# A change to a kernel

A Trainium2 kernel in raw Bass. Each change is traced through the code before it is run; then its result is given, and at the end why.

## The inputs

From the reference program:

~~~python
kernel_name = 'mk_sandwich_d2_jaxref_r8_cc8d99'
~~~

The reference program's inputs, by name, type and shape:

~~~text
L0_attn_hidden_states: float32 [2, 512, 512]
L0_attn_Wq: float32 [4096, 512]
L0_attn_Wk: float32 [1024, 512]
L0_attn_Wv: float32 [1024, 512]
L0_attn_Wo: float32 [512, 4096]
L0_ffn_lora_A: float32 [8, 16, 512]
L0_ffn_lora_B: float32 [8, 512, 16]
L0_ffn_W: float32 [512, 512]
L0_ffn_bias: float32 [512]
L0_ffn_lora_weights: float32 [8]
L1_attn_Wq: float32 [512, 4096]
L1_attn_bq: float32 [4096]
L1_attn_Wk: float32 [512, 4096]
L1_attn_bk: float32 [4096]
L1_attn_Wv: float32 [512, 4096]
L1_attn_bv: float32 [4096]
L1_attn_Wo: float32 [4096, 512]
L1_attn_bo: float32 [512]
L1_attn_gq: float32 [128]
L1_attn_gk: float32 [128]
L1_ffn_w1: float32 [1376, 512]
L1_ffn_w3: float32 [1376, 512]
L1_ffn_w2: float32 [512, 1376]
L1_ffn_lora_A1: float32 [16, 512]
L1_ffn_lora_B1: float32 [1376, 16]
L1_ffn_lora_A3: float32 [16, 512]
L1_ffn_lora_B3: float32 [1376, 16]
L1_ffn_lora_A2: float32 [16, 1376]
L1_ffn_lora_B2: float32 [512, 16]
~~~

## The kernel

This version passes the check below. Parts that the changes do not touch are left out, as marked.

~~~python
from contextlib import ExitStack
import concourse.bass as bass
from concourse import mybir
ALU = mybir.AluOpType
ACT = mybir.ActivationFunctionType
AXX = mybir.AxisListType.X
F32 = mybir.dt.float32
F32R = mybir.dt.float32r
P = 128
B, S, D = 2, 512, 512
T = B * S
TT = T // P
TB = S // P
C = D // P
HD = 128
NH = 32
GH = 4
NG = NH // GH
SLOTS = GH * B
TILES = SLOTS * TB
# ... lines 21 to 28 left out
TURN, EVAC, PV, OUT = 2, 3, 7, 8
TAIL = OUT + TILES
def steps_of(*items):
    by = {}
    for step, item in sorted(items, key=lambda x: x[0]):
        by.setdefault(step, []).append(item)
    return by
def in_order(by):
    return [x for step in sorted(by) for x in by[step]]
FIRST_BANK0 = [("k", 0), ("v", 0), ("vt", 0), ("q", 0)]
# ... lines 39 to 58 left out
QK = ("q", "k")
def any_use(x):
    return True
def of_qk(x):
# ... lines 63 to 65 left out
class Before:
    def __init__(self, first_bank, first_work):
        self.order, self.work_order = first_bank, first_work
    def done(self, x, kind=any_use):
        return sum(map(kind, self.order[:self.order.index(x) + 1]))
    def parity(self, x, kind=any_use):
        return (self.done(x, kind) - kind(x)) % 2
    def work_done(self, x):
        return self.work_order.index(x) + 1
class Body:
    def __init__(self, i, first, last, bank, bank_next, work, work_next, before):
        self.i, self.first, self.last = i, first, last
        self.bank_at = steps_of(*bank, *([] if last else bank_next))
        self.work_at = steps_of(*work, *([] if last else work_next))
        self.order = in_order(self.bank_at)
        self.work_order = in_order(self.work_at)
        self.whole = in_order(steps_of(*bank, *bank_next))
        self.n_work = len(work) + len(work_next)
        self.before = before
        self.next_work = {x for _, x in work_next}
        self.prev = before if first else Body(i - 1, True, False, bank, bank_next, work, work_next, before)
    def start(self, kind=any_use):
        return self.i * sum(map(kind, self.whole)) + sum(map(kind, self.before.order))
    def done(self, x, kind=any_use):
        return self.start(kind) + sum(map(kind, self.order[:self.order.index(x) + 1]))
    def parity(self, x, kind=any_use):
        return sum(map(kind, self.order[:self.order.index(x)])) % 2
# ... lines 93 to 96 left out
    def uses(self, n):
# ... lines 98 to 100 left out
    def lagged(self, n, of=TILES):
        return n < of and (n >= 0 or not self.first)
    def steps(self):
        return range(TAIL if self.last else TILES)
    def slot_at(self, n, lag):
        slot, t = divmod(n - lag, TB)
        return slot if t == 0 and self.lagged(slot, SLOTS) else None
def wait_past(engine, sem, m, per, count):
    if m.first and not (isinstance(count, int) and count > 0):
        return
    engine.wait_ge(sem, m.i * per + count)
class Split:
    def __init__(self, hi, lo):
        self.hi, self.lo = hi, lo
    def __getitem__(self, at):
        return Split(self.hi[at], self.lo[at])
    @property
    def passes(self):
        return self.hi, self.lo
def product(nc, out, left, right, first=True, last=True):
    nc.tensor.matmul(out, left.hi, right.lo, start=first, stop=False, skip_group_check=True)
    nc.tensor.matmul(out, left.lo, right.hi, start=False, stop=False, skip_group_check=True)
    return nc.tensor.matmul(out, left.hi, right.hi, start=False, stop=last, skip_group_check=True)
def rest(engine, out, full, hi):
    return engine.tensor_tensor(out, full, hi.bitcast(F32), ALU.subtract)
class Program:
    def __init__(self, nc, a):
        self.nc, self.a = nc, a
    def sb(self, ctx, name, shape, dt=F32):
        return ctx.enter_context(self.nc.sbuf_tensor(name, shape, dt))
    def split(self, ctx, name, shape):
        return Split(self.sb(ctx, name + "_hi", shape, F32R), self.sb(ctx, name + "_lo", shape, F32R))
# ... lines 133 to 136 left out
    def banks(self, ctx, name, n):
        return [ctx.enter_context(self.nc.psum_tensor(f"{name}{i}", [P, 512], F32)) for i in range(n)]
    def sem(self, ctx, name):
        return ctx.enter_context(self.nc.semaphore(name))
class RowNorms:
    def __init__(self, p, ctx, ctx0, name, rounds, half):
        self.half = half
        self.stats = p.sb(ctx, f"{name}_stats", [P, rounds, TT, 6])
        self.mean_var = p.sb(ctx, f"{name}_mean_var", [P, rounds, TT, 2])
        self.var = p.sb(ctx, f"{name}_var", [P, rounds, TT])
        self.rstd = p.sb(ctx, f"{name}_rstd", [P, rounds, TT])
        self.bias = p.sb(ctx, f"{name}_bias", [P, rounds, TT])
        sems = lambda what: [p.sem(ctx0, f"{name}_{what}{r}") for r in range(rounds)]
        self.measured, self.rooted, self.biased, self.normed = map(sems, "measured rooted biased normed".split())
    def sums(self, dve, r, t, rows):
        dve.bn_stats(self.stats[:, r, t], rows).then_inc(self.measured[r], 1)
    def spread(self, dve, *tiles):
        for r, t in tiles:
            dve.wait_ge(self.measured[r], 3 * t + 1)
            dve.bn_aggr(self.mean_var[:, r, t], self.stats[:, r, t]).then_inc(self.measured[r], 1)
        for r, t in tiles:
            dve.wait_ge(self.measured[r], 3 * t + 2)
            dve.tensor_scalar(self.var[:, r, t:t + 1], self.mean_var[:, r, t, 1:2], LN_EPS, None, ALU.add)\
                .then_inc(self.measured[r], 1)
    def root(self, pool, r, t):
        pool.wait_ge(self.measured[r], 3 * t + 3)
        pool.tensor_tensor(self.rstd[:, r, t:t + 1], self.var[:, r, t:t + 1], self.half[:, 0:1], ALU.pow)\
            .then_inc(self.rooted[r], 1)
    def center(self, dve, r, t):
        dve.wait_ge(self.rooted[r], t + 1)
        dve.scalar_tensor_tensor(self.bias[:, r, t:t + 1], self.mean_var[:, r, t, 0:1], -1.0,
                                 self.rstd[:, r, t:t + 1], ALU.mult, ALU.mult).then_inc(self.biased[r], 1)
    def scaled(self, act, r, t, out, rows):
# ... lines 170 to 175 stand in the diff
    L = f"l{layer}"
    tables = ((BANK0, BANK0_NEXT, WORK0, WORK0_NEXT, Before(FIRST_BANK0, FIRST_WORK0)) if causal
              else (BANK1, BANK1_NEXT, WORK1, WORK1_NEXT, Before(FIRST_BANK1, FIRST_WORK1)))
    before = tables[-1]
    HI = ("vt",) if causal else ("v", "tq", "tk")
    def of_hi(x):
        return x[0] in HI
    width = [(t + 1) * P if causal else S for t in range(TB)]
    with ExitStack() as ctx:
        sb = lambda n, s, dt=F32: p.sb(ctx, f"{L}_{n}", s, dt)
        split = lambda n, s: p.split(ctx, f"{L}_{n}", s)
        sem = lambda n: p.sem(ctx0, f"{L}_{n}")
        score = p.banks(ctx, f"{L}_score", 2)
        turned = p.banks(ctx, f"{L}_turned", 2)
        pv_bank, = p.banks(ctx, f"{L}_pv", 1)
        out_bank, = p.banks(ctx, f"{L}_out", 1)
        general = p.banks(ctx, f"{L}_general", 2)
        NPR = 4
        probs = sb("probs", [P, NPR, S])
        probsT = split("probsT", [P, TB, S])
        qT = split("qT", [P, 2, S])
        kT = split("kT", [P, 2, S])
        oT = split("oT", [P, S])
        w_out = split("w_out", [P, 2, D])
        stage = sb("stage", [P, 2, 512])
        negtop = sb("negtop", [P, TILES])
        total = sb("total", [P, TILES])
        inv = sb("inv", [P, TILES])
        s_score, s_negtop, s_exp, s_inv, s_norm, s_turn, s_turn_hi, s_turn_lo = map(
            sem, "score negtop exp inv norm turn turn_hi turn_lo".split())
        s_pv, s_o_hi, s_o_lo, s_out, s_added = map(sem, "pv o_hi o_lo out added".split())
        s_bank, s_bank_hi, s_free = map(sem, "bank bank_hi bank_free".split())
        s_stage = [sem("stage_even"), sem("stage_odd")]
        s_w_hi, s_w = sem("w_hi"), sem("w")
        s_const, s_zero = sem("const"), sem("zero")
        if causal:
            trig = sb("trig", [P, 4, S])
            mask_raw = sb("mask_raw", [P, P])
            mask = sb("mask", [P, P], F32R)
            ident_r = sb("ident_r", [P, P], F32R)
            s_mask = sem("mask")
            rope = sb("rope", [P, 2, 2, S])
            v_turn = sb("v_turn", [P, S])
            v = split("v", [P, B, TB * HD])
            w_q = split("w_q", [P, 2, C * HD])
            w_k = split("w_k", [P, C * HD])
            w_v = split("w_v", [P, C * HD])
            z = rope[:, 1]
            norms = RowNorms(p, ctx, ctx0, "first_norm", 1, half)
            s_x, s_x_turn, s_x_hi, s_x_lo = [sem("x_in0"), sem("x_in1")], sem("x_turn"), sem("x_hi"), sem("x_lo")
            s_rope_swap, s_rope_sin, s_rope_add, s_rope_hi, s_rope_lo = map(
                sem, "rope_swap rope_sin rope_add rope_hi rope_lo".split())
        else:
            y = sb("y", [P, B, 2, TB, GH * HD])
            v = split("v", [P, TB, GH * HD])
            w_q = split("w_q", [P, C, GH * HD])
            w_k = split("w_k", [P, C, GH * HD])
            w_v = split("w_v", [P, C, GH * HD])
# ... lines 234 to 240 left out
            s_sq, s_var, s_rrms, s_yn, s_gain = map(sem, "sq var rrms yn gain".split())
            s_bq, s_bk, s_bv, s_bo = map(sem, "bq bk bv bo".split())
        def w_dest(x):
            kind, j = x
            if kind == "wo":
                return w_out[:, j % 2]
            w = {"wq": w_q, "wk": w_k, "wv": w_v}[kind]
            if causal:
                return w[:, j % 2] if kind == "wq" else w[:, :]
            return w[:, j]
        def w_source(x, group):
            kind, j = x
            if kind == "wo" or (causal and kind == "wq"):
                return a[f"{L}_{kind}"][group * GH + j % GH]
            return a[f"{L}_{kind}"][group] if causal else a[f"{L}_{kind}"][group * C + j]
# ... lines 256 to 258 left out
        def loop(engine, body):
            body(Body(0, True, False, *tables))
            with engine.Fori(1, NG - 1) as i:
                body(Body(i, False, False, *tables))
            body(Body(NG - 1, False, True, *tables))
        block = ctx.enter_context(nc.Block())
        AHEAD, WEIGHTS_AT = 2, 6
        def columns(t):
            return slice(t * P, (t + 1) * P)
        def x_turned(t):
            return turned[t % 2][:].rearrange("p (c t) -> p c t", c=C)
        @block.sync
        def _(sp):
            if causal:
                for b in range(B):
                    rows = slice(b * TB, (b + 1) * TB)
                    sp.dma_start(acc[:, rows], x_rows[:, rows]).then_inc(s_x[b], 16)
            def load(k, group, x, free):
                if free is not None:
                    sp.wait_ge(s_w, free)
                sp.dma_start(stage[:, k % 2], w_source(x, group)).then_inc(s_stage[k % 2], 16)
            for k, x in enumerate(before.work_order):
                load(k, 0, x, k - 1 if k >= 2 else None)
                if k == 1 and causal:
                    sp.dma_start(trig[:], a["trig"]).then_inc(s_const, 16)
                    sp.dma_start(mask_raw[:], a["mask"]).then_inc(s_const, 16)
                if k == 1 and not causal:
                    sp.dma_start(b_qk[:, 0], a["l1_bq"][0:1].to_broadcast([P, GH * HD])).then_inc(s_bq, 16)
                    sp.dma_start(b_qk[:, 1], a["l1_bk"][0:1].to_broadcast([P, GH * HD])).then_inc(s_bk, 16)
                    sp.dma_start(gains[:, 0:1], a["l1_gq"]).then_inc(s_const, 16)
                    sp.dma_start(gains[:, 1:2], a["l1_gk"]).then_inc(s_const, 16)
                    sp.dma_start(b_v_all[:], a["l1_bv"]).then_inc(s_const, 16)
                    sp.dma_start(acc[:, 0], a["l1_bo"].to_broadcast([P, D])).then_inc(s_bo, 16)
            def body(m):
# ... lines 293 to 306 left out
        def _(pe):
            def bank_use(x, m, part=range(C)):
# ... lines 309 to 311 left out
                bank = general[m.parity(x)]
# ... lines 313 to 325 left out
                elif causal:
                    w = {"q": ("wq", x[1]), "k": ("wk", 0), "v": ("wv", 0)}[kind]
                    if 0 in part:
                        own = m is before or x not in (("q", 1), ("k", 1), ("v", 1))
                        pe.wait_ge(s_w, (m if own else m.prev).work_done(w))
                    batch = x[1] // GH if kind == "q" else x[1]
# ... lines 332 to 345 left out
            def halves(x, n):
                return causal and x[0] != "vt" and n > 0
# ... lines 348 to 458 left out
            def rope_swap(x, m):
                r, count = m.parity(x, of_qk), m.done(x, of_qk)
                act.wait_ge(s_bank, m.done(x))
                if m is not before:
                    act.wait_ge(s_rope_add, count - 2)
                bank, h = general[m.parity(x)], HD // 2
                act.activation(rope[0:h, r, 1], bank[h:HD, :], ACT.Copy)
                act.activation(rope[h:HD, r, 1], bank[0:h, :], ACT.Copy).then_inc(s_rope_swap, 1)
            def rope_hi(x, m):
                act.wait_ge(s_rope_add, m.done(x, of_qk))
                to = qT.hi[:, x[1] % 2] if x[0] == "q" else kT.hi[:, x[1]]
                act.activation(to, rope[:, m.parity(x, of_qk), 0], ACT.Copy).then_inc(s_rope_hi, 1)
# ... lines 471 to 507 left out
            def exponentials(m, n):
                t = n % TB
                act.wait_ge(s_negtop, m.i * TILES + n + 1)
                wait_past(act, s_turn, m, TILES, n - NPR + 1)
                act.activation(probs[:, n % NPR, 0:width[t]], score[n % 2][:, 0:width[t]], ACT.Exp,
                               bias=negtop[:, n:n + 1], accum_out=total[:, n:n + 1]).then_inc(s_exp, 1)
# ... lines 514 to 555 left out
        def _(dve):
            def bank_use(x, m):
# ... lines 558 to 562 left out
                if causal and kind in QK:
# ... lines 564 to 568 left out
                    last = dve.tensor_tensor(rope[:, r, 0], bank[:], trig[:, 2 * (kind == "q")], ALU.mult)
# ... lines 570 to 577 left out
                elif kind == "tk":
                    last = dve.scalar_tensor_tensor(kT.lo[:, x[1] % 2], bank[:], gains[:, 2:3],
                                                    kT.hi[:, x[1] % 2].bitcast(F32), ALU.mult, ALU.subtract)
                else:
# ... lines 582 to 584 left out
                    last = dve.tensor_tensor(y[:, x[1], r, x[2]], bank[:], b_qk[:, r], ALU.add)
# ... lines 586 to 632 left out
            def add_rows(m, j):
                slot, t = divmod(j % TILES, TB)
                row = slot // GH * TB + t
                wait_past(dve, s_out, m, TILES, j + 1)
                dve.tensor_tensor(acc[:, row], out_of(m, j)[:], acc[:, row], ALU.add).then_inc(s_added, 1)
# ... lines 638 to 674 left out
            def work(x, m, k):
                w0 = m.work_start() if m is not before else 0
                pool.wait_ge(s_w_hi, w0 + k + 1)
                rest(pool, w_dest(x).lo, stage[:, k % 2], w_dest(x).hi).then_inc(s_w, 1)
            def rope_add(x, m):
                r, count = m.parity(x, of_qk), m.done(x, of_qk)
                pool.wait_ge(s_rope_swap, count)
                pool.tensor_tensor(rope[:, r, 1], rope[:, r, 1], trig[:, 2 * (x[0] == "q") + 1], ALU.mult)\
                    .then_inc(s_rope_sin, 1)
                pool.wait_ge(s_rope_sin, count)
                pool.wait_ge(s_free, m.done(x))
                pool.tensor_tensor(rope[:, r, 0], rope[:, r, 0], rope[:, r, 1], ALU.add).then_inc(s_rope_add, 1)
            def rope_lo(x, m):
                r = m.parity(x, of_qk)
                pool.wait_ge(s_rope_hi, m.done(x, of_qk))
                hi, lo = (qT.hi[:, x[1] % 2], qT.lo[:, x[1] % 2]) if x[0] == "q" else (kT.hi[:, x[1]], kT.lo[:, x[1]])
                rest(pool, lo, rope[:, r, 0], hi).then_inc(s_rope_lo, 1)
# ... lines 692 to 744 left out
def linear_phase(p, ctx0, xT, acc, ident, half, x_rows, kept):
    nc, a = p.nc, p.a
    NR = 8 * RK
    ATTN, LIN_IN, LIN_OUT, NEXT_IN = range(4)
    AT = {"attn": 0, "add": 1, "lin_in": 2, "turn": 3, "rows": 4, "take": 5, "lin_out": 6, "add_out": 7,
          "next_in": 8, "turn_next": 9}
    WEIGHTS_AT = 2
    with ExitStack() as ctx:
        sb = lambda n, s, dt=F32: p.sb(ctx, f"lin_{n}", s, dt)
        split = lambda n, s: p.split(ctx, f"lin_{n}", s)
        sem = lambda n: p.sem(ctx0, f"lin_{n}")
        x = sb("x", [P, TT, D])
        z, z_next = sb("z", [P, 2, D]), sb("z_next", [P, 2, D])
        w_raw, a_raw, b_raw = sb("w_raw", [P, C, D]), sb("a_raw", [NR, D]), sb("b_raw", [NR, D])
        mix, bias, whole = sb("mix", [NR, 1]), sb("bias", [P, D]), sb("whole", [P, C, D])
        la, lb, w = split("la", [NR, D]), split("lb", [NR, D]), split("w", [P, C, D])
        merge, rows = p.banks(ctx, "lin_merge", 2), p.banks(ctx, "lin_rows", 2)
        turned, turned_next = p.banks(ctx, "lin_turned", 2), p.banks(ctx, "lin_turned_next", 2)
        norms = RowNorms(p, ctx, ctx0, "lin_norm", 4, half)
        s_x = [sem("x_in0"), sem("x_in1")]
        s_a, s_b, s_w, s_bias = sem("a_in"), sem("b_in"), sem("w_in"), sem("bias_in")
        s_scaled, s_hi, s_lo, s_merged, s_whole, s_w_hi, s_w_lo, s_rows, s_taken = map(
            sem, "scaled hi lo merged whole w_hi w_lo rows taken".split())
        s_add, s_add_out, s_turn, s_x_hi, s_x_lo, s_turn_next, s_next_hi, s_next_lo, s_kept = map(
            sem, "add add_out turn x_hi x_lo turn_next next_hi next_lo kept".split())
        block = ctx.enter_context(nc.Block())
# ... lines 771 to 775 left out
        steps = range(TT + AT["turn_next"])
# ... lines 777 to 853 left out
                for t in tiles_at(step, "add"):
# ... lines 855 to 893 left out
                for t in tiles_at(step, "rows"):
# ... lines 895 to 933 left out
def swiglu_phase(p, ctx0, xT, xT_words, acc, ident, half, kept, out_rows):
# ... lines 935 to 937 left out
    AT = {"attn": 0, "add": 1, "ffn_in": 2, "turn": 3}
# ... lines 939 to 942 left out
    with ExitStack() as ctx:
        sb = lambda n, s, dt=F32: p.sb(ctx, f"ffn_{n}", s, dt)
        split = lambda n, s: p.split(ctx, f"ffn_{n}", s)
        sem = lambda n: p.sem(ctx0, f"ffn_{n}")
# ... lines 947 to 958 left out
        rows = p.banks(ctx, "ffn_rows", TB)
        norms = RowNorms(p, ctx, ctx0, "ffn_norm", 3, half)
        s_x = [sem("x_in0"), sem("x_in1")]
        s_side = sem("side_in")
        s_tile = [sem("tile_even"), sem("tile_odd")]
        s_raw = [[sem(f"{w}_{k}") for k in ("even", "odd")] for w in ("w1", "w3", "w2")]
        s_tile_hi, s_tile_lo, s_merged, s_whole, s_w_hi, s_w_lo = map(
            sem, "tile_hi tile_lo merged whole w_hi w_lo".split())
        s_h1, s_h3, s_gate, s_gated, s_g_hi, s_g_lo, s_used, s_rows, s_taken = map(
            sem, "h1 h3 gate gated g_hi g_lo used rows taken".split())
        s_add, s_turn, s_x_hi, s_x_lo, s_kept, s_out_add, s_stored = map(
            sem, "add turn x_hi x_lo kept out_add stored".split())
        s_back = [sem("x_back0"), sem("x_back1")]
        block = ctx.enter_context(nc.Block())
        weights = w1, w3, w2
# ... lines 974 to 1149 left out
        def _(dve):
# ... lines 1151 to 1154 left out
            def whole(o):
                for j in range(3):
                    k = 3 * o + j
                    dve.wait_ge(s_raw[j][o % 2], 16 * (o // 2 + 1))
                    dve.wait_ge(s_merged, k + 1)
                    dve.tensor_tensor(raw(j, o), merge[k % 2][:], raw(j, o), ALU.add).then_inc(s_whole, 1)
            def norm_steps(steps):
                for step in steps:
                    if step == SIDE_AT:
                        dve.wait_ge(s_tile_hi, 1)
                        dve.scalar_tensor_tensor(side[32:64], side_raw[32:64], 2.0, side[32:64].bitcast(F32),
                                                 ALU.mult, ALU.subtract).then_inc(s_tile_lo, 1)
# ... lines 1167 to 1179 left out
                    for t in tiles_at(step, "turn"):
                        dve.wait_ge(s_x_hi, t + 1)
                        rest(dve, xT.lo[:, :, cols(t)], by_chunk(rows[t % TB]), xT.hi[:, :, cols(t)])\
                            .then_inc(s_x_lo, 1)
# ... lines 1184 to 1187 left out
            def add_out(t):
                dve.wait_ge(norms.normed[FFN_OUT], t + 1)
                x_t = x_back[t // TB][t % TB]
                dve.tensor_tensor(x_t, x_t, acc[:, t], ALU.add).then_inc(s_out_add, 1)
            norm_steps(FIRST)
            for b in range(B):
                for o in range(HT):
# ... lines 1195 to 1215 left out
                    dve.tensor_tensor(gated[b], h3[:], gate[b], ALU.mult).then_inc(s_gated, 1)
                    dve.wait_ge(s_g_hi, n + 1)
                    rest(dve, gT.lo[:, n % 2], gated[b], gT.hi[:, n % 2]).then_inc(s_g_lo, 1)
# ... lines 1219 to 1229 left out
        def _(pool):
            def whole_lo(o):
                for j in range(3):
                    pool.wait_ge(s_w_hi, 3 * o + j + 1)
                    rest(pool, weights[j].lo[:, o], raw(j, o), weights[j].hi[:, o]).then_inc(s_w_lo, 1)
            def norm_steps(steps):
                for step in steps:
                    if step == WHOLE_LO_AT:
                        whole_lo(0)
                    for t in tiles_at(step, "add"):
                        pool.wait_ge(s_x[t // TB], 16)
                        pool.wait_ge(norms.normed[ATTN], t + 1)
                        pool.tensor_tensor(x[:, t], x[:, t], acc[:, t], ALU.add).then_inc(s_add, 1)
                    for t in tiles_at(step, "attn"):
                        norms.root(pool, ATTN, t)
                    for t in tiles_at(step, "ffn_in"):
                        norms.root(pool, FFN_IN, t)
            norm_steps(FIRST)
            for o in range(HT):
                if o + 1 < HT:
                    whole_lo(o + 1)
                norm_steps(LATER.get(o, ()))
            for t in range(TT):
                norms.root(pool, FFN_OUT, t)
def build(nc, a, out):
    p = Program(nc, a)
    with ExitStack() as ctx:
        ident = p.sb(ctx, "ident", [P, P])
        half = p.sb(ctx, "half", [P, TB * GH])
        acc = p.sb(ctx, "acc", [P, TT, D])
        xT, xT_words = p.split_and_words(ctx, "xT", [P, C, T])
        made = p.sem(ctx, "made")
        x_rows = a["x"].rearrange("(t p) d -> p t d", p=P)
        out_rows = out.rearrange("(t p) d -> p t d", p=P)
        kept = nc.dram_tensor("x_kept", [T, D], F32, kind="Internal").ap().rearrange("(t p) d -> p t d", p=P)
        with nc.Block() as block:
            @block.gpsimd
            def _(pool):
                pool.memset(ident[:], 0.0).then_inc(made, 1)
                pool.wait_ge(made, 1)
                pool.affine_select(out=ident[:], in_=ident[:], compare_op=ALU.not_equal, fill=1.0, base=0,
# ... lines 1271 to 1277 stand in the diff
def layout(v):
    import numpy as np
    f = {k: np.asarray(x) for k, x in v.items()}
    tall = lambda w, n: w.T.reshape(C, P, n, HD).transpose(2, 1, 0, 3).reshape(n, P, C * HD)
    wide = lambda w: w.reshape(C, P, NG, GH * HD).transpose(2, 0, 1, 3).reshape(NG * C, P, GH * HD)
    inv_freq = (1.0 / np.float32(10000.0) ** (np.arange(0, HD, 2, dtype=np.float32) / np.float32(HD)))
    angle = np.arange(S, dtype=np.float32)[None, :] * inv_freq.astype(np.float32)[:, None]
    c, s = np.cos(angle), np.sin(angle)
    ahead = np.arange(P)[None, :] > np.arange(P)[:, None]
    out = {
        "x": f["L0_attn_hidden_states"].reshape(T, D),
        "l0_wq": tall(f["L0_attn_Wq"], NH), "l0_wk": tall(f["L0_attn_Wk"], NG), "l0_wv": tall(f["L0_attn_Wv"], NG),
        "l0_wo": f["L0_attn_Wo"].T.reshape(NH, HD, D),
        "trig": np.stack([x * k for k in (1.0, SCALE) for x in (np.concatenate([c, c]), np.concatenate([-s, s]))], 1),
        "mask": np.where(ahead, MASKED, 0.0),
        "l0_w": f["L0_ffn_W"].T, "l0_a": f["L0_ffn_lora_A"].reshape(8 * RK, D),
        "l0_b": f["L0_ffn_lora_B"].transpose(0, 2, 1).reshape(8 * RK, D), "l0_bias": f["L0_ffn_bias"].reshape(1, D),
        "l0_mix": f["L0_ffn_lora_weights"].reshape(8, 1),
        "l1_wq": wide(f["L1_attn_Wq"]), "l1_wk": wide(f["L1_attn_Wk"]), "l1_wv": wide(f["L1_attn_Wv"]),
        "l1_wo": f["L1_attn_Wo"].reshape(NH, HD, D),
        "l1_bq": f["L1_attn_bq"].reshape(NG, GH * HD), "l1_bk": f["L1_attn_bk"].reshape(NG, GH * HD),
        "l1_bv": f["L1_attn_bv"].reshape(NH, HD).T, "l1_bo": f["L1_attn_bo"].reshape(1, D),
        "l1_gq": f["L1_attn_gq"].reshape(HD, 1), "l1_gk": f["L1_attn_gk"].reshape(HD, 1),
    }
    def padded(w):
        return np.concatenate([w, np.zeros((w.shape[0], HP - HID), w.dtype)], axis=1)
    def thrice(w):
        three = np.zeros((3, 32, w.shape[1]), w.dtype)
        three[:, :RK] = w
        return three.reshape(96, w.shape[1])
# ... lines 1308 to 1326 left out
~~~

## The check

Each version is built for the chip and then run in the instruction-level simulator with its race detector on. The run must end, and the outputs must be finite and agree with the reference within bounds. A version can fail by a data race, a semaphore race, a deadlock, NaN or inf, wrong values, a read of memory that it has not written, or a refusal by the build. The simulator fills memory that was never written with NaN and refuses most reads of bytes that still belong to an earlier tile. The race detector takes semaphore waits and drains, with what follows from them, as order. Queue order serves between TensorE's matmuls and transposes, except in the row-tile case below; on another engine it does not order a compute instruction's write after an earlier compute instruction's read, whatever the distance. It also counts as data races, when nothing orders them, two engines on one PSUM bank and 32-partition quadrant, reads included; two matmuls from different row tiles of one tiling mode into one bank and quadrant; and two Pool instructions in which different Q7 cores both read or both write the same 16 partitions, the cores being counted from each operand's start partition. A wait on an engine's compute instruction covers its earlier compute instructions. Most reads of SBUF or PSUM bytes last written under another tensor's name are refused, padding included.

## Change 1, to the kernel above

~~~diff
--- before.py
+++ after.py
@@ -170,6 +170,485 @@
         act.wait_ge(self.biased[r], t + 1)
         act.activation(out, rows, ACT.Identity, bias=self.bias[:, r, t:t + 1], scale=self.rstd[:, r, t:t + 1])\
             .then_inc(self.normed[r], 1)
+GROUP_USES = {"q": SLOTS, "pv": SLOTS, "k": B, "v": B, "vt": B}
+class Uses:
+    def __init__(self, at, before):
+        self.at, self.before = at, before
+        self.whole = [x for n, x in sorted((n, x) for n, x in at if n < TILES)]
+        self.late = [x for n, x in at if x[1] < 0]
+class Weights:
+    def __init__(self, at, before):
+        self.at, self.before = at, before
+        self.whole = [x for n, x in sorted(at)]
+class Group:
+    def __init__(self, i, first, last, uses, weights, end):
+        self.i, self.first, self.last = i, first, last
+        self.table, self.weights, self.end = uses, weights, end
+        at = [(n, x) for n, x in uses.at if (x[1] >= 0 or not first) and
+              (n < TILES and x[1] < GROUP_USES[x[0]] if last else n < TILES)]
+        if last:
+            at += [(n + TILES, (x[0], x[1] + GROUP_USES[x[0]])) for n, x in uses.at if x[1] < 0]
+        self.order = [x for n, x in sorted(at)]
+        self.uses_at = steps_of(*at)
+        self.loads_at = steps_of(*[(n, x) for n, x in weights.at if not (last and x[2])])
+        self.loads = in_order(self.loads_at)
+    def start(self, kind=any_use):
+        skipped = 0 if self.first else sum(map(kind, self.table.late))
+        return self.i * sum(map(kind, self.table.whole)) + sum(map(kind, self.table.before)) - skipped
+    def own(self, x):
+        return x in self.order
+    def done(self, x, kind=any_use):
+        if x in self.order:
+            return self.start(kind) + sum(map(kind, self.order[:self.order.index(x) + 1]))
+        if self.first:
+            return sum(map(kind, self.table.before[:self.table.before.index(x) + 1]))
+        whole, earlier = self.table.whole, (x[0], x[1] + GROUP_USES[x[0]])
+        n = whole.index(earlier)
+        assert all(y in whole[:n] for y in self.table.late)
+        return self.start(kind) + sum(map(kind, whole[:n + 1])) - sum(map(kind, whole))
+    def parity(self, x, kind=any_use):
+        fixed = sum(map(kind, self.table.before)) - (0 if self.first else sum(map(kind, self.table.late)))
+        return (fixed + sum(map(kind, self.order[:self.order.index(x)]))) % 2
+    def load_start(self):
+        return self.i * len(self.weights.whole) + len(self.weights.before)
+    def loaded(self, kind, head):
+        if (kind, head, 0) in self.loads:
+            return self.load_start() + self.loads.index((kind, head, 0)) + 1
+        if self.first:
+            return self.weights.before.index((kind, head, 0)) + 1
+        return self.load_start() - len(self.weights.whole) + self.weights.whole.index((kind, head, 1)) + 1
+    def loaded_next(self, kind, head):
+        return self.load_start() + self.loads.index((kind, head, 1)) + 1
+    def lagged(self, n, of=TILES):
+        return n < of and (n >= 0 or not self.first)
+    def steps(self):
+        return range(self.end if self.last else TILES)
+    def slot_at(self, n, lag):
+        slot, t = divmod(n - lag, TB)
+        return slot if t == 0 and self.lagged(slot, SLOTS) else None
+class FirstUses:
+    first = True
+    def __init__(self, order):
+        self.order = order
+    def done(self, x, kind=any_use):
+        return sum(map(kind, self.order[:self.order.index(x) + 1]))
+    def parity(self, x, kind=any_use):
+        return (self.done(x, kind) - kind(x)) % 2
+NORM_LAG, BLOCK_LAG, MOVE_LAG, LAND_LAG, PV_LAG, OUT_LAG = 1, 2, 5, 9, 11, 12
+END0 = TILES + OUT_LAG
+PER_MOVE = TB * TB * 16
+USES0 = ([(4 * s - 4, ("q", s)) for s in range(1, SLOTS + 1)]
+         + [(n, (kind, b)) for b, at in ((1, (6, 9, 14)), (2, (18, 21, 26))) for kind, n in zip(("k", "v", "vt"), at)]
+         + [((4 * s + PV_LAG) % TILES, ("pv", s - SLOTS * (4 * s + PV_LAG >= TILES))) for s in range(SLOTS)])
+LOADS0 = ([(4 * h + 1, ("wo", h, 0)) for h in range(GH)] + [(7, ("wk", 0, 1)), (11, ("wv", 0, 1))]
+          + [(4 * h + 15, ("wq", h, 1)) for h in range(GH)])
+FIRST_LOADS0 = [("wk", 0, 0), ("wv", 0, 0)] + [("wq", h, 0) for h in range(GH)]
+def of_turned(x):
+    return x[0] in ("vt", "pv")
+def grouped_attention(p, ctx0, xT, acc, ident, half, x_rows):
+    nc, a = p.nc, p.a
+    before = FirstUses(FIRST_BANK0)
+    uses, weights = Uses(USES0, FIRST_BANK0), Weights(LOADS0, FIRST_LOADS0)
+    width = [(t + 1) * P for t in range(TB)]
+    with ExitStack() as ctx:
+        sb = lambda n, s, dt=F32: p.sb(ctx, f"l0_{n}", s, dt)
+        split = lambda n, s: p.split(ctx, f"l0_{n}", s)
+        sem = lambda n: p.sem(ctx0, f"l0_{n}")
+        score = p.banks(ctx, "l0_score", 2)
+        out_bank = p.banks(ctx, "l0_out", TB)
+        general = p.banks(ctx, "l0_general", 2)
+        NPR = 4
+        probs = sb("probs", [P, NPR, S])
+        blocks = sb("blocks", [P, 2, TB, TB, P])
+        with ExitStack() as early:
+            moved = p.sb(early, "l0_moved", [P, 2, TB, TB, P])
+        probsT_lo = sb("probsT_lo", [P, 2, TB, TB, P], F32R)
+        probsT_hi = sb("probsT_hi", [P, TB, TB, P], F32R)
+        qT = split("qT", [P, 2, S])
+        kT = split("kT", [P, B, S])
+        oT = split("oT", [P, 2, S])
+        w_out = split("w_out", [P, GH, D])
+        w_q = split("w_q", [P, GH, C * HD])
+        w_k = split("w_k", [P, C * HD])
+        w_v = split("w_v", [P, C * HD])
+        v = split("v", [P, B, TB * HD])
+        v_turn = sb("v_turn", [P, S])
+        w_raw = sb("w_raw", [P, 2, 512])
+        trig = sb("trig", [P, 4, S])
+        mask = sb("mask", [P, S])
+        rope = sb("rope", [P, 2, 2, S])
+        negtop = sb("negtop", [P, TILES])
+        total = sb("total", [P, TILES])
+        inv = sb("inv", [P, TILES])
+        z = rope[:, 1]
+        x_turn = out_bank[0:2]
+        norms = RowNorms(p, ctx, ctx0, "first_norm", 1, half)
+        s_score, s_negtop, s_exp, s_inv, s_norm, s_block = map(sem, "score negtop exp inv norm block".split())
+        s_move = [sem("move_even"), sem("move_odd")]
+        s_land_hi, s_land_lo = sem("land_hi"), sem("land_lo")
+        s_bank, s_bank_hi, s_free, s_out, s_added = map(sem, "bank bank_hi bank_free out added".split())
+        s_raw = [sem("raw_even"), sem("raw_odd")]
+        s_w_hi, s_w = sem("w_hi"), sem("w")
+        s_const, s_zero, s_clear = sem("const"), sem("zero"), sem("clear")
+        s_x, s_x_turn, s_x_hi, s_x_lo = [sem("x_in0"), sem("x_in1")], sem("x_turn"), sem("x_hi"), sem("x_lo")
+        s_rope_swap, s_rope_sin, s_rope_add, s_rope_hi, s_rope_lo = map(
+            sem, "rope_swap rope_sin rope_add rope_hi rope_lo".split())
+        W = {"wq": w_q, "wo": w_out}
+        def w_dest(x):
+            kind, h, _ = x
+            return W[kind][:, h] if kind in W else {"wk": w_k, "wv": w_v}[kind][:, :]
+        def w_source(x, group):
+            kind, h, _ = x
+            return a[f"l0_{kind}"][group * GH + h] if kind in W else a[f"l0_{kind}"][group]
+        def loop(engine, body):
+            body(Group(0, True, False, uses, weights, END0))
+            with engine.Fori(1, NG - 1) as i:
+                body(Group(i, False, False, uses, weights, END0))
+            body(Group(NG - 1, False, True, uses, weights, END0))
+        def columns(t):
+            return slice(t * P, (t + 1) * P)
+        def x_turned(t):
+            return x_turn[t % 2][:].rearrange("p (c t) -> p c t", c=C)
+        def by_quarter(rows):
+            return rows.rearrange("p (g x) -> p g x", g=TB)
+        def by_token(bank):
+            return bank[:].rearrange("p (g t i) -> p t g i", g=TB, t=TB)
+        def tokens(rows):
+            return rows.rearrange("p (t g i) -> p t g i", g=TB, t=TB)
+        def landing_chunks(n, m):
+            for lag, chunks in ((LAND_LAG, (0, 1)), (LAND_LAG + 1, (2, 3))):
+                slot = m.slot_at(n, lag)
+                if slot is not None:
+                    for k in chunks:
+                        yield slot, k
+        AHEAD, WEIGHTS_AT = 2, 6
+        block = ctx.enter_context(nc.Block())
+        @block.sync
+        def _(sp):
+            for b in range(B):
+                rows = slice(b * TB, (b + 1) * TB)
+                sp.dma_start(acc[:, rows], x_rows[:, rows]).then_inc(s_x[b], 16)
+            def load(k, group, x, free):
+                if free is not None:
+                    sp.wait_ge(s_w, free)
+                sp.dma_start(w_raw[:, k % 2], w_source(x, group)).then_inc(s_raw[k % 2], 16)
+            for k, x in enumerate(weights.before):
+                load(k, 0, x, k - 1 if k >= 2 else None)
+                if k == 1:
+                    sp.dma_start(trig[:], a["trig"]).then_inc(s_const, 16)
+                    sp.dma_start(mask[:, S - P:S], a["mask"]).then_inc(s_const, 16)
+            def move(m, slot):
+                wait_past(sp, s_block, m, TILES, TB * (slot + 1))
+                sp.nop(nofuse=True)
+                if not (m.first and slot < 2):
+                    sp.wait_ge(s_bank, m.done(("pv", slot - 2)))
+                else:
+                    sp.wait_ge(s_clear, 1)
+                for g in range(TB):
+                    for c in range(TB):
+                        sp.dma_start(moved[32 * c:32 * c + 32, slot % 2, :, g],
+                                     blocks[32 * g:32 * g + 32, slot % 2, :, c]).then_inc(s_move[slot % 2], 16)
+            def body(m):
+                for n in m.steps():
+                    for x in m.loads_at.get(n, []):
+                        k = m.loads.index(x)
+                        load(k, m.i + x[2], x, m.load_start() + k - 1)
+                    slot = m.slot_at(n, MOVE_LAG)
+                    if slot is not None:
+                        move(m, slot)
+            loop(sp, body)
+        @block.tensor
+        def _(pe):
+            def bank_use(x, m, part=range(C)):
+                kind, j = x
+                if 0 in part and (m is not before or m.done(x) > 2):
+                    pe.wait_ge(s_free, m.done(x) - 2)
+                bank = general[m.parity(x)]
+                if kind == "pv":
+                    wait_past(pe, s_land_lo, m, TILES, TB * (j + 1))
+                    b, h = divmod(j % SLOTS, GH)
+                    if h == 0:
+                        pe.wait_ge(s_free, m.done(("vt", b)))
+                    for k in range(TB):
+                        seen = slice(k * 32, P)
+                        right = Split(probsT_hi[:, k, :, seen], probsT_lo[:, j % 2, k, :, seen])
+                        last = product(nc, by_quarter(bank[:])[:, :, seen], v[:, b, k * HD:(k + 1) * HD], right,
+                                       k == 0, k == TB - 1)
+                elif kind == "vt":
+                    pe.wait_ge(s_free, m.done(("v", j)))
+                    for t in range(TB):
+                        last = pe.transpose(bank[:, t * P:(t + 1) * P], v_turn[:, t * P:(t + 1) * P], ident[:])
+                else:
+                    batch, h = divmod(j % SLOTS, GH) if kind == "q" else (j % B, 0)
+                    ahead = m is not before and j >= GROUP_USES[kind]
+                    if 0 in part:
+                        if m is before:
+                            pe.wait_ge(s_w, weights.before.index((f"w{kind}", h, 0)) + 1)
+                        else:
+                            pe.wait_ge(s_w, (m.loaded_next if ahead else m.loaded)(f"w{kind}", h))
+                    left = w_dest((f"w{kind}", h, 0))
+                    for c in part:
+                        last = product(nc, bank[:], left[:, c * HD:(c + 1) * HD],
+                                       xT[:, c, batch * S:(batch + 1) * S], c == 0, c == C - 1)
+                if C - 1 in part:
+                    last.then_inc(s_bank, 1)
+            def halves(x, n):
+                return x[0] in ("q", "k", "v") and n > 0
+            for t in range(TT):
+                pe.wait_ge(norms.normed[0], t + 1)
+                if t >= 2:
+                    pe.wait_ge(s_x_lo, t - 1)
+                for c in range(C):
+                    last = pe.transpose(x_turn[t % 2][:, c * P:(c + 1) * P], z[:, t % 2, c * P:(c + 1) * P], ident[:])
+                last.then_inc(s_x_turn, 1)
+            pe.wait_ge(s_x_lo, TT)
+            for x in before.order:
+                bank_use(x, before)
+            def project(m, slot, t):
+                b, h = divmod(slot, GH)
+                if t == 0:
+                    pe.wait_ge(s_free, m.done(("pv", slot)))
+                    if b >= 0:
+                        pe.wait_ge(s_w, m.loaded("wo", h))
+                if h == 0:
+                    wait_past(pe, s_added, m, B * TB, TB * (b - 1) + t + 1)
+                last = product(nc, out_bank[t][:], oT[:, slot % 2, t * P:(t + 1) * P], w_out[:, h], h == 0, h == GH - 1)
+                last.then_inc(s_out, 1)
+            def body(m):
+                for n in m.steps():
+                    if n < TILES:
+                        slot, t = divmod(n, TB)
+                        if t == 0:
+                            pe.wait_ge(s_rope_lo, m.done(("q", slot), of_qk))
+                        wait_past(pe, s_exp, m, TILES, n - 1)
+                        last = product(nc, score[n % 2][:, 0:width[t]], qT[:, slot % 2, t * P:(t + 1) * P],
+                                       kT[:, slot // GH, 0:width[t]])
+                        last.then_inc(s_score, 1)
+                    if m.lagged(n - OUT_LAG):
+                        project(m, *divmod(n - OUT_LAG, TB))
+                    for x in m.uses_at.get(n, []):
+                        bank_use(x, m, range(C // 2, C) if halves(x, n) else range(C))
+                    for x in m.uses_at.get(n + 1, []):
+                        if n + 1 < TILES and halves(x, n + 1):
+                            bank_use(x, m, range(C // 2))
+            loop(pe, body)
+        @block.scalar
+        def _(act):
+            def work(x, m, k):
+                if m is before:
+                    start = 0
+                else:
+                    start = m.load_start()
+                    kind, h, _ = x
+                    if kind == "wo":
+                        wait_past(act, s_out, m, TILES, TB * (h + GH + 1 - SLOTS))
+                    else:
+                        act.wait_ge(s_bank, m.done(("q", GH + h) if kind == "wq" else (kind[1], 1)))
+                act.wait_ge(s_raw[k % 2], 8 * (start + k - k % 2) + 16)
+                act.activation(w_dest(x).hi, w_raw[:, k % 2], ACT.Copy).then_inc(s_w_hi, 1)
+            def bank_hi(x, m):
+                kind, j = x
+                bank = general[m.parity(x)]
+                act.wait_ge(s_bank, m.done(x))
+                if kind == "vt":
+                    act.activation(v.hi[:, j % B], bank[:], ACT.Copy).then_inc(s_bank_hi, 1)
+                else:
+                    wait_past(act, s_out, m, TILES, TB * (j - 1))
+                    act.activation(tokens(oT.hi[:, j % 2]), by_token(bank), ACT.Copy).then_inc(s_bank_hi, 1)
+            def rope_swap(x, m):
+                r, count = m.parity(x, of_qk), m.done(x, of_qk)
+                act.wait_ge(s_bank, m.done(x))
+                if m is not before:
+                    act.wait_ge(s_rope_add, count - 2)
+                bank, h = general[m.parity(x)], HD // 2
+                act.activation(rope[0:h, r, 1], bank[h:HD, :], ACT.Copy)
+                act.activation(rope[h:HD, r, 1], bank[0:h, :], ACT.Copy).then_inc(s_rope_swap, 1)
+            def rope_hi(x, m):
+                act.wait_ge(s_rope_add, m.done(x, of_qk))
+                to = qT.hi[:, x[1] % 2] if x[0] == "q" else kT.hi[:, x[1] % B]
+                act.activation(to, rope[:, m.parity(x, of_qk), 0], ACT.Copy).then_inc(s_rope_hi, 1)
+            for t in range(TT + 1):
+                if t == WEIGHTS_AT:
+                    for k in range(AHEAD):
+                        work(weights.before[k], before, k)
+                if t < TT:
+                    if t >= 2:
+                        act.wait_ge(s_x_turn, t - 1)
+                    norms.scaled(act, 0, t, z[:, t % 2], acc[:, t])
+                if t >= 1:
+                    act.wait_ge(s_x_turn, t)
+                    act.activation(xT.hi[:, :, columns(t - 1)], x_turned(t - 1), ACT.Copy).then_inc(s_x_hi, 1)
+            for k in range(AHEAD, len(weights.before)):
+                work(weights.before[k], before, k)
+            for x in before.order:
+                if x[0] == "vt":
+                    bank_hi(x, before)
+                elif x[0] in QK:
+                    rope_swap(x, before)
+                    rope_hi(x, before)
+            def exponentials(m, n):
+                t = n % TB
+                act.wait_ge(s_negtop, m.i * TILES + n + 1)
+                wait_past(act, s_block, m, TILES, n - NPR + 1)
+                act.activation(probs[:, n % NPR, 0:width[t]], score[n % 2][:, 0:width[t]], ACT.Exp,
+                               bias=negtop[:, n:n + 1], scale=-1.0, accum_out=total[:, n:n + 1]).then_inc(s_exp, 1)
+            def landed_hi(m, slot, k):
+                if k == 0:
+                    wait_past(act, s_move[slot % 2], m, SLOTS // 2 * PER_MOVE, (slot // 2 + 1) * PER_MOVE)
+                seen = slice(k * 32, P)
+                act.activation(probsT_hi[:, k, :, seen], moved[:, slot % 2, k, :, seen], ACT.Copy)\
+                    .then_inc(s_land_hi, 1)
+            def body(m):
+                for n in m.steps():
+                    if n < TILES:
+                        exponentials(m, n)
+                    for slot, k in landing_chunks(n, m):
+                        landed_hi(m, slot, k)
+                    for x in m.uses_at.get(n - 1, []):
+                        if x[0] in QK:
+                            rope_hi(x, m)
+                    for x in m.loads_at.get(n, []):
+                        work(x, m, m.loads.index(x))
+                    for x in m.uses_at.get(n, []):
+                        if of_turned(x):
+                            bank_hi(x, m)
+                        elif x[0] in QK:
+                            rope_swap(x, m)
+            loop(act, body)
+        @block.vector
+        def _(dve):
+            def bank_use(x, m):
+                kind, j = x
+                bank = general[m.parity(x)]
+                if of_turned(x):
+                    dve.wait_ge(s_bank_hi, m.done(x, of_turned))
+                else:
+                    dve.wait_ge(s_bank, m.done(x))
+                if kind in QK:
+                    r = m.parity(x, of_qk)
+                    count = m.done(x, of_qk)
+                    if m is not before:
+                        dve.wait_ge(s_rope_lo, count - 2)
+                    dve.wait_ge(s_rope_swap, count)
+                    last = dve.tensor_tensor(rope[:, r, 0], bank[:], trig[:, 2 * (kind == "q")], ALU.mult)
+                elif kind == "v":
+                    last = dve.tensor_copy(v_turn[:], bank[:])
+                elif kind == "vt":
+                    last = rest(dve, v.lo[:, j % B], bank[:], v.hi[:, j % B])
+                else:
+                    last = rest(dve, tokens(oT.lo[:, j % 2]), by_token(bank), tokens(oT.hi[:, j % 2]))
+                last.then_inc(s_free, 1)
+            for t in range(TT + 2):
+                if t < TT:
+                    dve.wait_ge(s_x[t // TB], 16)
+                    norms.sums(dve, 0, t, acc[:, t])
+                    norms.spread(dve, (0, t))
+                    norms.center(dve, 0, t)
+                if t >= 2:
+                    dve.wait_ge(s_x_hi, t - 1)
+                    rest(dve, xT.lo[:, :, columns(t - 2)], x_turned(t - 2), xT.hi[:, :, columns(t - 2)])\
+                        .then_inc(s_x_lo, 1)
+            dve.wait_ge(s_const, 32)
+            for x in before.order:
+                bank_use(x, before)
+            dve.memset(mask[:, 0:S - P], 0.0).then_inc(s_zero, 1)
+            for t in range(TT):
+                last = dve.memset(acc[:, t], 0.0)
+            last.then_inc(s_zero, 1)
+            dve.wait_ge(s_zero, 2)
+            def tops(m, n):
+                w = width[n % TB]
+                dve.wait_ge(s_score, m.i * TILES + n + 1)
+                dve.nop(nofuse=True)
+                dve.tensor_tensor_reduce(out=score[n % 2][:, 0:w], in0=score[n % 2][:, 0:w], in1=mask[:, S - w:S],
+                                         scale=-1.0, scalar=3.0e38, op0=ALU.add, op1=ALU.min,
+                                         accum_out=negtop[:, n:n + 1]).then_inc(s_negtop, 1)
+            def turn_blocks(m, n):
+                slot, t = divmod(n, TB)
+                wait_past(dve, s_norm, m, TILES, n + 1)
+                if t == 0:
+                    wait_past(dve, s_move[slot % 2], m, SLOTS // 2 * PER_MOVE, slot // 2 * PER_MOVE)
+                if m.first and n == 0:
+                    dve.wait_ge(s_clear, 1)
+                w = width[t]
+                to = blocks[:, slot % 2].rearrange("p k c x -> p (k c) x")[:, 0:w // 32, 32 * t:32 * t + 32]
+                dve.transpose(to, probs[:, n % NPR, 0:w]).then_inc(s_block, 1)
+            def landed_lo(m, slot, k):
+                wait_past(dve, s_land_hi, m, TILES, TB * slot + k + 1)
+                seen = slice(k * 32, P)
+                rest(dve, probsT_lo[:, slot % 2, k, :, seen], moved[:, slot % 2, k, :, seen], probsT_hi[:, k, :, seen])\
+                    .then_inc(s_land_lo, 1)
+            def add_rows(m, b, t):
+                wait_past(dve, s_out, m, TILES, TB * (b * GH + GH - 1) + t + 1)
+                row = b % B * TB + t
+                dve.tensor_tensor(acc[:, row], out_bank[t][:], acc[:, row], ALU.add).then_inc(s_added, 1)
+            def body(m):
+                for n in m.steps():
+                    if m.lagged(n - NORM_LAG):
+                        j = (n - NORM_LAG) % TILES
+                        wait_past(dve, s_exp, m, TILES, n - NORM_LAG + 1)
+                        dve.reciprocal(inv[:, j:j + 1], total[:, j:j + 1]).then_inc(s_inv, 1)
+                    if n < TILES:
+                        tops(m, n)
+                    for slot, k in landing_chunks(n, m):
+                        landed_lo(m, slot, k)
+                    if m.lagged(n - BLOCK_LAG):
+                        turn_blocks(m, n - BLOCK_LAG)
+                    slot, t = divmod(n - OUT_LAG, TB)
+                    if m.lagged(n - OUT_LAG) and slot % GH == GH - 1:
+                        add_rows(m, slot // GH, t)
+                    for x in m.uses_at.get(n, []):
+                        bank_use(x, m)
+            loop(dve, body)
+        @block.gpsimd
+        def _(pool):
+            def work(x, m, k):
+                w0 = m.load_start() if m is not before else 0
+                pool.wait_ge(s_w_hi, w0 + k + 1)
+                rest(pool, w_dest(x).lo, w_raw[:, k % 2], w_dest(x).hi).then_inc(s_w, 1)
+            def rope_add(x, m):
+                r, count = m.parity(x, of_qk), m.done(x, of_qk)
+                pool.wait_ge(s_rope_swap, count)
+                pool.tensor_tensor(rope[:, r, 1], rope[:, r, 1], trig[:, 2 * (x[0] == "q") + 1], ALU.mult)\
+                    .then_inc(s_rope_sin, 1)
+                pool.wait_ge(s_rope_sin, count)
+                pool.wait_ge(s_free, m.done(x))
+                pool.tensor_tensor(rope[:, r, 0], rope[:, r, 0], rope[:, r, 1], ALU.add).then_inc(s_rope_add, 1)
+            def rope_lo(x, m):
+                r = m.parity(x, of_qk)
+                pool.wait_ge(s_rope_hi, m.done(x, of_qk))
+                hi, lo = (s.__getitem__((slice(None), x[1] % 2)) for s in
+                          ((qT.hi, qT.lo) if x[0] == "q" else (kT.hi, kT.lo)))
+                rest(pool, lo, rope[:, r, 0], hi).then_inc(s_rope_lo, 1)
+            pool.memset(blocks[:], 0.0).then_inc(s_clear, 1)
+            for t in range(TT):
+                if t == WEIGHTS_AT:
+                    for k in range(AHEAD):
+                        work(weights.before[k], before, k)
+                norms.root(pool, 0, t)
+            for k in range(AHEAD, len(weights.before)):
+                work(weights.before[k], before, k)
+            for x in before.order:
+                if x[0] in QK:
+                    rope_add(x, before)
+                    rope_lo(x, before)
+            def body(m):
+                for n in m.steps():
+                    if m.lagged(n - NORM_LAG):
+                        j = (n - NORM_LAG) % TILES
+                        tile = probs[:, j % NPR, 0:width[j % TB]]
+                        wait_past(pool, s_inv, m, TILES, n - NORM_LAG + 1)
+                        pool.nop(nofuse=True)
+                        pool.tensor_scalar(tile, tile, inv[:, j:j + 1], 1.0, ALU.mult, ALU.mult).then_inc(s_norm, 1)
+                    for x in m.uses_at.get(n - 2, []):
+                        if x[0] in QK:
+                            rope_lo(x, m)
+                    for x in m.loads_at.get(n, []):
+                        work(x, m, m.loads.index(x))
+                    for x in m.uses_at.get(n, []):
+                        if x[0] in QK:
+                            rope_add(x, m)
+            loop(pool, body)
 def attention_phase(p, ctx0, layer, xT, acc, ident, half, x_rows=None):
     nc, a = p.nc, p.a
     causal = layer == 0
@@ -1271,7 +1750,7 @@
                                    pattern=[[-1, P]], channel_multiplier=1).then_inc(made, 1)
                 pool.memset(half[:], -0.5).then_inc(made, 1)
                 pool.wait_ge(made, 3)
-        attention_phase(p, ctx, 0, xT, acc, ident, half, x_rows)
+        grouped_attention(p, ctx, xT, acc, ident, half, x_rows)
         linear_phase(p, ctx, xT, acc, ident, half, x_rows, kept)
         attention_phase(p, ctx, 1, xT, acc, ident, half)
         swiglu_phase(p, ctx, xT, xT_words, acc, ident, half, kept, out_rows)
~~~

### Trace

1. Hunks, in order.
   - Hunk 1 adds `Uses`, `Weights`, `Group`, `FirstUses`, the tables `USES0`, `LOADS0`, `FIRST_LOADS0`, and `grouped_attention`. This brings new SBUF tensors (`blocks`, `moved`, `probsT_lo`, `probsT_hi` and others) and PSUM banks `score` 2, `out_bank` 4, `general` 2. New semaphores include `s_block`, `s_move`, `s_land_hi`, `s_land_lo`, `s_clear`.
   - Hunk 2 makes `build` call it for layer 0. `attention_phase` stays for layer 1.

2. Space. PSUM takes 2+4+2 = 8 banks, exactly all. SBUF per partition: globals about 49.7 KB (`acc` 16384, `xT` 32768, `ident`, `half`). The phase holds 8192 + 16384 + 16384 (`moved`/`probsT_lo` shared) + 8192 + 3·8192 + 2·16384 + 2·4096 + 8192 + 2048 + 4096 + 8192 + 2048 + 8192 + about 740, near 148 KB. About 198 KB in all stays below about 208 KiB. Semaphores: 36 here against 37 in the replaced layer 0.

3. `moved` is taken inside `with ExitStack() as early` and released before `probsT_lo`, which has the same size. Does the overlap break a read? `landed_hi` reads `moved`, then `landed_lo` waits `s_land_hi >= TB * slot + k + 1` and overwrites the same elements under `probsT_lo`. Chunk k touches only its own elements. PE reads `probsT_lo` only over `seen`, which `landed_lo` wrote. The next DMA into that half waits `m.done(("pv", slot - 2))`. Every read therefore finds bytes last written under its own name.

4. Index of the transpose route. A 32x32 block transpose puts key 128k+32c+y, query 128t+32g+i at `blocks[32g+y, k, c, 32t+i]`. The DMA takes it to `moved[32c+y, k, g, 32t+i]`. The partition is now the key in its chunk, and `seen = slice(k * 32, P)` is t >= k. The columns come out as (g t i), which `by_token` turns back. Blocks above the diagonal are zero from the Pool memset, so whole DMAs read written bytes; `s_clear` orders it.

5. `s_move`: 16 DMAs of 16 make 256 = `PER_MOVE`. Slot 0 waits 256, slot 2 waits 512, both on even; slot -1 in group i waits 1024i on odd. Can a later move fill an earlier count? Slot s+2 needs `pv` s, which follows the landing wait of slot s. No partial count is taken.

6. Counts in `Group`. A whole group has 22 uses, `before` has 4, and the first group omits `pv` -2 and -1, so it has 20. Group 1 starts at 22+4-2 = 24 = 4+20. `done(("vt",0))` in a middle group maps to `("vt",2)` at step 26: 24+n+1-22 = n+3, equal to its position in the previous group. In the last group `pv` 6 and 7 move to steps 35 and 39, below `END0` = 44. Parities hold since 22 and 10 are even.

7. Weights. There are six before and ten a group, so the start stays even and `8 * (start + k - k % 2) + 16` is 16 per earlier load of that parity plus 16. `wq` h reloads at 4h+15 after `q` 4+h at 4h+12, and ACT waits on that `s_bank`. `wo` h waits `s_out` 4(h-3), the end of the previous group's slot 4+h. Closed by those waits.

8. `probsT_hi` has one buffer. `landed_hi` of slot s runs at 4s+9 and waits only the move; can PE still be reading slot s-1? On ACT, `bank_hi` for `pv` s-1 sits at 4s+7 and waits its `s_bank`, so PE has finished.

9. `oT` and `out_bank`. `wait_past(act, s_out, m, TILES, TB * (j - 1))` covers slot j-2. Project of slot j-2 ends at step 4j+7, before 4j+11, so there is no cycle. `h == 0` waits `s_added` for the previous batch, row tile t; the first one follows `s_x_lo` TT, which ends the `x_turn` use.

10. Score and softmax. PE waits `s_exp` n-1 before reusing `score[n % 2]`; DVE writes negated scores in place, and `ACT.Exp` with `scale=-1.0` and `negtop` gives exp(s - max). `probs[n % 4]` is rewritten after `s_block` n-3. `mask[:, S - w:S]` has the triangle in its last 128 columns, and zeros are set before `s_zero` 2.

11. Projections. `q` s lands at 4s-4 and overwrites `qT` of s-2, whose last score was 4s-5; `s_bank` covers it. `k` 2 at 18 follows batch 0's scores, and `vt` 2 at 26 follows `pv` 3 at 23. The first halves at step n wait `done - 2`: at step 8, `v` 1 waits `pv` -1, freed at step 7.

12. Waiting cycles. Tile 4s+3 is normalized at step 4s+4 and transposed at 4s+5; SP moves at 4s+5, chunks land at 4s+9 and 4s+10, and PV runs at 4s+11. SP loads at n wait for a load two back. No engine waits for its own later step.

13. `trig` on Pool. `rope_add` reads `trig` after `pool.wait_ge(s_rope_swap, count)` only; `dve.wait_ge(s_const, 32)` stands on DVE, and its order reaches Pool only at `s_free`, after this read. Is the DMA ordered before it? ACT runs all six `work` calls before `rope_swap`, so it waits full counts of loads 2 to 5. SP issued those after `trig`. The Trainium skill (DMA: Bandwidth & Descriptors) says a semaphore increment is strongly ordered and lands only after every earlier write of that SDMA engine. Both transfers have 128 partitions, so both use all 16 engines, and a full later count implies that `trig` landed. On the chip the read is ordered. Whether the detector credits it is not printed, and this remains the weak place.

14. Same-engine hazards on DVE and ACT: `acc` memset after `bn_stats` has the `measured` waits, and `acc` after ACT's read has `s_x_hi` 8. `add_rows` rereads a row two batches later, through `s_added` to `s_out`. `total`, `inv` and `negtop` are reused a group later behind `s_block`, `s_norm` and `s_exp`. All are ordered.

15. Operands: Pool touches only SBUF; DVE takes one PSUM input at a time; the `tokens`/`by_token` patterns have three free dims, as the three-pattern form allows. `dve.transpose` writes a [P, w/32, 32] view from [P, w], equal in elements.

16. Weighing: every buffer handover closes by a named wait. The one doubtful read is Pool's first `trig`, ordered by later full loads on the same 16 engines; a data race there is the main alternative. The riskiest new access is the `moved`/`probsT_lo` overlap, closed by `s_land_hi` and by `sp.wait_ge(s_bank, m.done(("pv", slot - 2)))`. The forecast is that the version passes.

Verdict before the run: it passes the check (chance of passing: 66 in 100).

### Result

The version passed the check.

## Why change 1 passed

A near version deadlocked:

~~~text
DeadlockException: Deadlock detected!
simulate(): machine quiescent with 42 timeline(s) still parked — deadlock:
  core 0 I-2373: parked on SemWait { wait: SyncWait { sync_type: semaphore, id: 123, ant_name: Some("l0_w"), wait_mode: sem_ge_imm, wait_value: Some(82), wait_reg: None }, receive_overhead_ns: 29 }
  core 0 I-2392: parked on DeviceAcqu
~~~

From that version to this one:

~~~diff
--- before.py
+++ after.py
@@ -213,11 +213,11 @@
         return self.i * len(self.weights.whole) + len(self.weights.before)
     def loaded(self, kind, head):
-        if (kind, head, 0) in self.weights.whole:
-            return self.load_start() + self.weights.whole.index((kind, head, 0)) + 1
+        if (kind, head, 0) in self.loads:
+            return self.load_start() + self.loads.index((kind, head, 0)) + 1
         if self.first:
             return self.weights.before.index((kind, head, 0)) + 1
         return self.load_start() - len(self.weights.whole) + self.weights.whole.index((kind, head, 1)) + 1
     def loaded_next(self, kind, head):
-        return self.load_start() + self.weights.whole.index((kind, head, 1)) + 1
+        return self.load_start() + self.loads.index((kind, head, 1)) + 1
     def lagged(self, n, of=TILES):
         return n < of and (n >= 0 or not self.first)
@@ -340,4 +340,5 @@
             def move(m, slot):
                 wait_past(sp, s_block, m, TILES, TB * (slot + 1))
+                sp.nop(nofuse=True)
                 if not (m.first and slot < 2):
                     sp.wait_ge(s_bank, m.done(("pv", slot - 2)))
@@ -507,6 +508,4 @@
                         if x[0] in QK:
                             rope_hi(x, m)
-                    if n == 0 and not m.first:
-                        pass
                     for x in m.loads_at.get(n, []):
                         work(x, m, m.loads.index(x))
@@ -561,4 +560,5 @@
                 w = width[n % TB]
                 dve.wait_ge(s_score, m.i * TILES + n + 1)
+                dve.nop(nofuse=True)
                 dve.tensor_tensor_reduce(out=score[n % 2][:, 0:w], in0=score[n % 2][:, 0:w], in1=mask[:, S - w:S],
                                          scale=-1.0, scalar=3.0e38, op0=ALU.add, op1=ALU.min,
~~~

The count most easily broken is PE's `pe.wait_ge(s_w, m.loaded("wo", h))` in `project` during the last group. That group drops every load with `x[2]` set, so `self.loads` holds only `wo` 0 to 3, while `weights.whole` holds ten loads. `load_start()` is 7·10 + 6 = 76, and the last group adds four increments, so `s_w` ends at 80.

The near version indexed `weights.whole`, whose order begins wo0, wo1, wk, wo2, wv, wo3. For head 3 that gives 76 + 5 + 1 = 82, two past the final value. The message shows exactly this: a wait on `l0_w` for 82, parked for ever. Head 2 would have waited for 80, which wo3's load still supplies. The second parked instruction is cut off in the message; it is likely downstream.

The passing version uses `self.loads.index((kind, head, 0))`, so head 3 waits for 76 + 3 + 1 = 80. In earlier groups `loads` and `whole` have the same order, so only the last group differs. The rule comes from the code: a semaphore wait must not exceed the value that the semaphore reaches with the increments the shortened trip issues. The message confirms it.

The trace in hindsight. The forecast was right. The gap is step 7: it recounts raw loads and reloads but never evaluates `loaded("wo", h)` in the last group, where four loads replace ten. Step 12's search for cycles passes that wait by as well. Step 6 did test the shortened last group, but for bank uses only.

The pass settles step 13's doubt for the checker: the detector did not refuse Pool's read of `trig`. It settles nothing about the chip, where the step's argument from later full loads stands on its own. Step 2's space total rests partly on left-out lines, those of `split_and_words`.

To carry over. When a peeled last trip drops some loads, recompute each semaphore wait in that trip from the loads it really issues, and compare the largest wait with the semaphore's final value.
